# A change to a kernel

A Trainium2 kernel in Tile for eight cores. Each change is traced through the code before it is run; then its result is given, and at the end why.

## The inputs

From the reference program:

~~~python
kernel_name = 'mk_recurrent_d1_jaxref_r4_ee35cf'
_drawn_inputs = setup_float32
def setup_float32(seed: int=0):
    np.random.seed(seed)
    _w = jnp.asarray
    def _L0_attn_setup():
        import jax, jax.numpy as jnp
        import numpy as np
        N_HEADS = 16
        ROPE_BASE = 10000.0
        def _rope(x):
            B, L, H, Dh = x.shape
            half = Dh // 2
            inv_freq = 1.0 / ROPE_BASE ** (jnp.arange(0, half, dtype=jnp.float32) / half)
            ang = jnp.arange(L, dtype=jnp.float32)[:, None] * inv_freq[None, :]
            cos = jnp.concatenate([jnp.cos(ang), jnp.cos(ang)], axis=-1).astype(x.dtype)
            sin = jnp.concatenate([jnp.sin(ang), jnp.sin(ang)], axis=-1).astype(x.dtype)
            cos = cos[None, :, None, :]
            sin = sin[None, :, None, :]
            x1, x2 = (x[..., :half], x[..., half:])
            rot = jnp.concatenate([-x2, x1], axis=-1)
            return x * cos + rot * sin
        key = jax.random.key(0)
        k1, k2, k3 = jax.random.split(key, 3)
        B, L, D = (2, 512, 256)
        x = jax.random.normal(k1, (B, L, D), dtype=jnp.float32)
        w_qkv = jax.random.normal(k2, (3 * D, D), dtype=jnp.float32) * D ** (-0.5)
        w_out = jax.random.normal(k3, (D, D), dtype=jnp.float32) * D ** (-0.5)
        return {'x': x, 'w_qkv': w_qkv, 'w_out': w_out}
    _L0_attn_in = _L0_attn_setup()
    def _L0_ffn_setup():
        import jax, jax.numpy as jnp
        import numpy as np
        B, S, H, E, D = (4, 1024, 256, 8, 64)
        key = jax.random.key(0)
        k0, k1, k2, k3, k4 = jax.random.split(key, 5)
        scale_h = 1.0 / np.sqrt(H)
        scale_d = 1.0 / np.sqrt(D)
        return {'x': jax.random.normal(k0, (B, S, H), dtype=jnp.float32), 'gate_w': jax.random.normal(k1, (E, H), dtype=jnp.float32) * scale_h, 'wg': jax.random.normal(k2, (E, H, D), dtype=jnp.float32) * scale_h, 'wu': jax.random.normal(k3, (E, H, D), dtype=jnp.float32) * scale_h, 'wd': jax.random.normal(k4, (E, D, H), dtype=jnp.float32) * scale_d}
    _L0_ffn_in = _L0_ffn_setup()
    _d = {'L0_attn_x': _L0_attn_in['x'], 'L0_attn_w_qkv': _L0_attn_in['w_qkv'], 'L0_attn_w_out': _L0_attn_in['w_out'], 'L0_ffn_gate_w': _L0_ffn_in['gate_w'], 'L0_ffn_wg': _L0_ffn_in['wg'], 'L0_ffn_wu': _L0_ffn_in['wu'], 'L0_ffn_wd': _L0_ffn_in['wd']}
    _x0 = _d['L0_attn_x']
    _d['L0_attn_x'] = jax.random.normal(jax.random.fold_in(jax.random.key(0), 1), (2, 2048, 256), dtype=_x0.dtype)
    del _x0
    return _d
def setup_float32(seed=0):
    import zlib
    import numpy as np
    out = dict(_drawn_inputs(seed))
    spreads = {}
    factors = {}
    for name, (base, spread) in spreads.items():
        noise = np.random.default_rng([zlib.crc32(name.encode()), seed]).standard_normal(out[name].shape)
        drawn = base * np.exp(spread * noise) if base else spread * noise
        out[name] = jnp.asarray(drawn.astype(out[name].dtype))
    for name, factor in factors.items():
        out[name] = (out[name] * factor).astype(out[name].dtype)
    return out
def setup_inputs():
    return {k: jnp.asarray(v).astype(jnp.bfloat16) for k, v in setup_float32(0).items()}
~~~

## The kernel

This version passes the check below.

~~~python
import numpy as np
import ml_dtypes
import concourse.bass as bass
import concourse.tile as tile
from concourse import mybir
F32 = mybir.dt.float32
BF16 = mybir.dt.bfloat16
ALU = mybir.AluOpType
AF = mybir.ActivationFunctionType
AX = mybir.AxisListType
B, L, D = 2, 2048, 256
H, DH = 16, 16
E, FD = 8, 64
EPS = 1e-5
NCH = 4
RING = 3
RSUM_MIN, RSUM_MAX = 1e-36, 1e25
RUNS = [(0, 0, 512), (1, 0, 512), (2, 0, 256), (3, 0, 256), (2, 256, 256), (3, 256, 128), (3, 384, 64), (3, 448, 64)]
def input_shard_spec():
    return {"L0_attn_x": ("core_a", None, None)}
def _tables():
    half = DH // 2
    inv = (1.0 / np.float32(10000.0) ** (np.arange(half, dtype=np.float32) / half)).astype(np.float32)
    ang = np.arange(L, dtype=np.float32)[:, None] * inv[None, :]
    cos, sin = np.cos(ang), np.sin(ang)
    pos = np.arange(L).reshape(NCH, 128, 4).transpose(0, 2, 1).reshape(-1)
    c8, s8 = cos[pos].T, sin[pos].T
    c16, s16 = np.concatenate([c8, c8]), np.concatenate([s8, s8])
    tk = np.tile(np.concatenate([c16, s16]), (4, 1)).reshape(128, NCH, 512)
    cq = 0.25 * np.tile(np.concatenate([c16, c16]), (4, 1)).reshape(128, NCH, 512)
    sq = 0.25 * np.tile(np.concatenate([s16, s16]), (4, 1)).reshape(128, NCH, 512)
    tk = np.concatenate([tk, tk[:, :3]], axis=1)
    bf = ml_dtypes.bfloat16
    return tk.astype(bf), np.stack([cq, sq], axis=2).astype(bf)
def _expanders():
    keep = np.zeros((16, 16), np.float32)
    rot = np.zeros((16, 16), np.float32)
    for d in range(16):
        keep[d, d] = 1
    for d in range(8):
        rot[d + 8, d] = -1
        rot[d, d + 8] = 1
    out = np.zeros((4, 128, 128), np.float32)
    out[3] = np.eye(128)
    for h in range(4):
        for half in (0, 64):
            r, c = slice(half + h * 16, half + h * 16 + 16), h * 32
            for m, (a, b) in enumerate(((keep, keep), (rot, rot), (keep, rot))):
                out[m, r, c : c + 16] = a
                out[m, r, c + 16 : c + 32] = b
    return np.ascontiguousarray(out.transpose(1, 0, 2)).astype(ml_dtypes.bfloat16)
def _den_rows():
    sel = np.zeros((128, 260), np.float32)
    sel[:, 0:128] = np.eye(128)
    for m in range(128):
        sel[32 * (m // 32) + 16, 128 + m] = 1
    for h in range(4):
        sel[32 * h + 16, 256 + h] = 1
    return sel
def kernel(tc, ins, outs):
    nc = tc.nc
    x = ins["L0_attn_x"]
    wqkv, wout = ins["L0_attn_w_qkv"], ins["L0_attn_w_out"]
    gate, wg, wu, wd = (ins["L0_ffn_" + n] for n in ("gate_w", "wg", "wu", "wd"))
    out = outs[0]
    tk_np, cs_np = _tables()
    tk_d = nc.inline_tensor(tk_np, name="rope_k")
    cs_d = nc.inline_tensor(cs_np, name="rope_q")
    ex_d = nc.inline_tensor(_expanders(), name="expanders")
    sd_d = nc.inline_tensor(_den_rows(), name="den_rows")
    io_d = nc.inline_tensor(np.tile(np.arange(E, dtype=np.float32), (128, 4, 1)), name="iota_e")
    from contextlib import ExitStack
    with ExitStack() as es:
        const = es.enter_context(tc.sbuf_pool(name="const", bufs=1))
        work = es.enter_context(tc.sbuf_pool(name="work", bufs=2))
        pp = es.enter_context(tc.sbuf_pool(name="pp", bufs=6))
        ps_s = es.enter_context(tc.psum_pool(name="ps_s", bufs=RING))
        ps_o = es.enter_context(tc.psum_pool(name="ps_o", bufs=1))
        ps_m = es.enter_context(tc.psum_pool(name="ps_m", bufs=7 - 2 * RING))
        def misc(shape, dtype=F32):
            return ps_m.tile(shape, dtype, tag="m", name="m")
        pid = nc.sync.partition_id()
        xr = [const.tile([128, 4, 256], BF16, name=f"x{c}") for c in range(NCH)]
        w_sb = const.tile([128, 6, 256], BF16, name="w_sb")
        ex_sb = const.tile([128, 4, 128], BF16, name="ex_sb")
        ident = ex_sb[:, 3]
        tk = const.tile([128, NCH, 512], BF16, name="tk")
        cs = const.tile([128, 2, 512], BF16, name="cs")
        def load_x(c, ts=slice(0, 4)):
            off = nc.sync.snap(((pid + c) & 3) * 512)
            nc.sync.dma_start(
                out=xr[c][:, ts, :], in_=x[0, bass.ds(off, 512), :].rearrange("(p t) d -> p t d", t=4)[:, ts, :]
            )
        nc.scalar.dma_start(out=w_sb[:], in_=wqkv[:, :].rearrange("(b p) d -> p b d", p=128))
        load_x(0, slice(0, 2))
        load_x(0, slice(2, 4))
        nc.sync.dma_start(out=ex_sb[:], in_=ex_d[:, :, :])
        load_x(1)
        r = nc.sync.snap(pid & 3)
        nc.sync.dma_start(out=cs[:], in_=cs_d[:, bass.ds(r, 1), :, :].rearrange("p o a n -> p (o a) n"))
        nc.sync.dma_start(out=tk[:], in_=tk_d[:, bass.ds(r, NCH), :])
        for c in range(2, NCH):
            load_x(c)
        wout_sb = const.tile([128, 2, 256], BF16, name="wout_sb")
        nc.sync.dma_start(out=wout_sb[:], in_=wout[:, :].rearrange("(b p) d -> p b d", p=128))
        gate_sb = const.tile([E, 256], BF16, name="gate_sb")
        nc.sync.dma_start(out=gate_sb[:], in_=gate[:, :])
        iota = const.tile([128, 4, E], F32, name="iota")
        nc.sync.dma_start(out=iota[:], in_=io_d[:, :, :])
        selden = const.tile([128, 260], F32, name="selden")
        nc.sync.dma_start(out=selden[:], in_=sd_d[:, :])
        wg_sb = const.tile([128, 2, E, FD], BF16, name="wg_sb")
        wu_sb = const.tile([128, 2, E, FD], BF16, name="wu_sb")
        for kk in range(2):
            for src, dst in ((wg, wg_sb), (wu, wu_sb)):
                nc.sync.dma_start(
                    out=dst[:, kk], in_=src[:, kk * 128 : (kk + 1) * 128, :].rearrange("e p d -> p e d")
                )
        wd_sb = const.tile([128, 4, 256], BF16, name="wd_sb")
        nc.sync.dma_start(
            out=wd_sb[:], in_=wd[:, :, :].rearrange("e d h -> (e d) h").rearrange("(b p) h -> p b h", p=128)
        )
        mhalf = const.tile([128, 4], F32, name="mhalf")
        ones = const.tile([128, 512], BF16, name="ones")
        wx = [const.tile([128, 3, 2, 128], BF16, name=f"wx{g}") for g in range(4)]
        wvT = const.tile([128, 2, 256], BF16, name="wvT")
        woT = const.tile([128, 2, 256], BF16, name="woT")
        gwT = const.tile([128, 2, E], BF16, name="gwT")
        def expand_mm(g, ps, ms=range(3)):
            rows = slice(64 * (g % 2), 64 * (g % 2) + 64)
            for i, m in enumerate(ms):
                for kk in range(2):
                    nc.tensor.matmul(
                        ps[:, i, kk, :],
                        w_sb[rows, g // 2 + (2 if m == 2 else 0), kk * 128 : (kk + 1) * 128],
                        ex_sb[rows, m, :],
                        start=True,
                        stop=True,
                    )
        def expand(g):
            ps = ps_s.tile([128, 2, 512], F32, name="s")
            pv = ps[:].rearrange("p a (m k n) -> p (a m) k n", m=2, k=2)
            expand_mm(g, pv)
            return lambda: act_copy(wx[g][:], pv[:, 0:3])
        def expand_part(g, ms):
            ps = misc([128, len(ms), 2, 128])
            expand_mm(g, ps, ms)
            dve_copy(wx[g][:, ms.start : ms.stop], ps[:])
        def flip_mm(src, extra=0):
            bank = misc([128, 512])
            warm(extra, bank[:])
            ps = bank[:, 0:256].bitcast(BF16).rearrange("p (k n) -> p k n", k=2)
            for kk in range(2):
                for b in range(2):
                    nc.tensor.transpose(
                        ps[:, kk, b * 128 : (b + 1) * 128], src[:, b, kk * 128 : (kk + 1) * 128], ident
                    )
            return ps
        act_copy = lambda o, i: nc.scalar.copy(out=o, in_=i)
        dve_copy = lambda o, i: nc.vector.tensor_copy(out=o, in_=i)
        xnT = [const.tile([128, 2, 512], BF16, name=f"xnT{c}") for c in range(NCH)]
        va_all = const.tile([128, 16, H, 32], BF16, name="va")
        va = [va_all[:, 4 * c : 4 * c + 4] for c in range(NCH)]
        kT_all = const.tile([128, 4, NCH * 512], BF16, name="kT")
        kT = [[kT_all[:, g, c * 512 : c * 512 + 512] for c in range(NCH)] for g in range(4)]
        qT_all = const.tile([128, 4 * 512], BF16, name="qT")
        qT = [qT_all[:, g * 512 : g * 512 + 512] for g in range(4)]
        nmean0 = const.tile([128, 4], F32, name="nmean0")
        sts, mvs, rstds, xns = {}, {}, {}, {}
        def stats(c, ts=range(4)):
            if c not in sts:
                sts[c] = work.tile([128, 4, 6], F32, name="st")
            for t in ts:
                nc.vector.bn_stats(out=sts[c][:, t, :], in_=xr[c][:, t, :])
        def moments(c):
            st = sts.pop(c)
            mv = work.tile([128, 4, 2], F32, name="mv")
            for t in range(4):
                nc.vector.bn_aggr(out=mv[:, t, :], in_=st[:, t, :])
            nmean = work.tile([128, 4], F32, name="nmean")
            nc.vector.tensor_scalar(nmean[:], mv[:, :, 0], -1.0, None, ALU.mult)
            ve = work.tile([128, 4], F32, name="ve")
            rstd = work.tile([128, 4], F32, name="rstd")
            nc.gpsimd.tensor_scalar(ve[:], mv[:, :, 1], 1.0, EPS, ALU.mult, ALU.add)
            nc.gpsimd.tensor_tensor(out=rstd[:], in0=ve[:], in1=mhalf[:], op=ALU.pow)
            nmr = work.tile([128, 4], F32, name="nmr")
            nc.gpsimd.tensor_tensor(out=nmr[:], in0=nmean[:], in1=rstd[:], op=ALU.mult)
            rstds[c] = rstd, nmr
        mv0 = const.tile([128, 4, 2], F32, name="mv0")
        epst = const.tile([128, 1], F32, name="epst")
        mv1 = const.tile([128, 4, 2], F32, name="mv1")
        def stats_moments(c, mv, ts):
            st = work.tile([128, 4, 6], F32, name="st")
            for i, t in enumerate(ts):
                nc.vector.bn_stats(out=st[:, t, :], in_=xr[c][:, t, :])
                if i:
                    nc.vector.bn_aggr(out=mv[:, t - 1, :], in_=st[:, t - 1, :])
            nc.vector.bn_aggr(out=mv[:, ts[-1], :], in_=st[:, ts[-1], :])
        def root(var):
            std = work.tile([128, 4], F32, name="std")
            n = var.shape[1]
            nc.scalar.activation(std[:, 0:n], var, AF.Sqrt, bias=epst[:])
            return std[:, 0:n]
        def one_over(std):
            rstd = work.tile([128, 4], F32, name="rstd")
            nc.vector.reciprocal(rstd[:, 0 : std.shape[1]], std)
            return rstd
        xns[0] = [const.tile([128, 256], BF16, name=f"xn0_{t}") for t in range(4)]
        xns[1] = [const.tile([128, 256], BF16, name=f"xn1_{t}") for t in range(4)]
        nmean1 = const.tile([128, 4], F32, name="nmean1")
        def centred(c, t, rstd, eng=None):
            (eng or nc.gpsimd).tensor_scalar(
                xns[c][t][:], xr[c][:, t, :], (nmean0, nmean1)[c][:, t : t + 1], rstd, ALU.add, ALU.mult
            )
        def normed(c, engines="PPPP"):
            rstd, nmr = rstds.pop(c)
            xns[c] = xn = [const.tile([128, 256], BF16, name=f"xn{c}_{t}") for t in range(4)]
            for t in range(4):
                if engines[t] == "A":
                    nc.scalar.activation(
                        xn[t][:], xr[c][:, t, :], AF.Identity, bias=nmr[:, t : t + 1], scale=rstd[:, t : t + 1]
                    )
                else:
                    (nc.vector if engines[t] == "D" else nc.gpsimd).tensor_scalar(
                        xn[t][:], xr[c][:, t, :], rstd[:, t : t + 1], nmr[:, t : t + 1], ALU.mult, ALU.add
                    )
        def turn_mm(ps, xn, ts):
            for t in ts:
                for kk in range(2):
                    nc.tensor.transpose(
                        ps[:, kk, t * 128 : (t + 1) * 128], xn[t][:, kk * 128 : (kk + 1) * 128], ident
                    )
        def turn(c):
            ps = misc([128, 2, 512], BF16)
            turn_mm(ps, xns.pop(c), range(4))
            dve_copy(xnT[c][:], ps[:])
        def turn_first(spare):
            xn = xns.pop(0)
            ps = [misc([128, 2, 512], BF16), spare[:, 0:512].bitcast(BF16).rearrange("p (k n) -> p k n", k=2)]
            for i in range(2):
                turn_mm(ps[i], xn, (2 * i, 2 * i + 1))
            for i in range(2):
                cols = slice(i * 256, i * 256 + 256)
                dve_copy(xnT[0][:, :, cols], ps[i][:, :, cols])
        def project(dst, g, m, c):
            for kk in range(2):
                nc.tensor.matmul(dst, wx[g][:, m, kk, :], xnT[c][:, kk, :], start=kk == 0, stop=kk == 1)
        def keys(g, c):
            ps = misc([128, 512])
            project(ps[:], g, 2, c)
            nc.vector.tensor_tensor(out=kT[g][c], in0=ps[:], in1=tk[:, c, :], op=ALU.mult)
        qtmps = {}
        def query_half(g, i):
            if i == 0:
                qtmps[g] = work.tile([128, 2, 512], F32, name="qtmp")
            ps = misc([128, 512])
            project(ps[:], g, i, 0)
            nc.vector.tensor_tensor(out=qtmps[g][:, i], in0=ps[:], in1=cs[:, i, :], op=ALU.mult)
            if i == 1:
                tmp = qtmps.pop(g)
                nc.gpsimd.tensor_tensor(out=qT[g], in0=tmp[:, 0], in1=tmp[:, 1], op=ALU.add)
        def values_mm(ps, c, ts):
            for i, t in enumerate(ts):
                for kk in range(2):
                    nc.tensor.matmul(
                        ps[:, i, :],
                        xnT[c][:, kk, t * 128 : (t + 1) * 128],
                        wvT[:, kk, :],
                        start=kk == 0,
                        stop=kk == 1,
                    )
        def values_out(ps, c, t0, n):
            dve_copy(
                va[c][:, t0 : t0 + n, :, 0:16].rearrange("p t h d -> p (t h) d"),
                ps.rearrange("p t (h d) -> p (t h) d", d=16),
            )
        def values(c, t2):
            ps = misc([128, 2, 256])
            values_mm(ps, c, (2 * t2, 2 * t2 + 1))
            values_out(ps[:], c, 2 * t2, 2)
        xT = const.tile([128, 2, 512], BF16, name="xT")
        oneh = const.tile([128, 4, E], F32, name="oneh")
        gsil = const.tile([128, 4, 256], F32, name="gsil")
        def router0():
            bank = misc([128, 512])
            warm(1, bank[:])
            ps = bank[:, 0:E].bitcast(BF16).rearrange("p (k n) -> p k n", k=2)
            for kk in range(2):
                nc.tensor.transpose(ps[:, kk, :], gate_sb[:, kk * 128 : (kk + 1) * 128], ident[0:E, 0:E])
            dve_copy(gwT[:], ps)
        def router1():
            ps = misc([128, 2, 512], BF16)
            for t in range(4):
                for kk in range(2):
                    nc.tensor.transpose(
                        ps[:, kk, t * 128 : (t + 1) * 128], xr[0][:, t, kk * 128 : (kk + 1) * 128], ident
                    )
            dve_copy(xT[:], ps[:])
        def router2():
            ps = misc([128, 5, E])
            for kk in range(2):
                nc.tensor.matmul(ps[:, 4, :], ones[:, 0:128], gwT[:, kk, :], start=kk == 0, stop=kk == 1)
            for t in range(4):
                for kk in range(2):
                    nc.tensor.matmul(
                        ps[:, t, :],
                        xT[:, kk, t * 128 : (t + 1) * 128],
                        gwT[:, kk, :],
                        start=kk == 0,
                        stop=kk == 1,
                    )
            raw = work.tile([128, 5, E], F32, name="raw")
            dve_copy(raw[:], ps[:])
            lg = work.tile([128, 4, E], F32, name="lg")
            for t in range(4):
                nc.vector.scalar_tensor_tensor(
                    out=lg[:, t, :],
                    in0=raw[:, 4, :],
                    scalar=nmean0[:, t : t + 1],
                    in1=raw[:, t, :],
                    op0=ALU.mult,
                    op1=ALU.add,
                )
            mx = work.tile([128, 4], F32, name="mx")
            nc.vector.tensor_reduce(out=mx[:], in_=lg[:], axis=AX.X, op=ALU.max)
            eq = work.tile([128, 4, E], F32, name="eq")
            nc.vector.tensor_tensor(
                out=eq[:], in0=lg[:], in1=mx[:].unsqueeze(2).to_broadcast([128, 4, E]), op=ALU.is_equal
            )
            nc.vector.scalar_tensor_tensor(
                out=eq[:], in0=eq[:], scalar=-float(E), in1=iota[:], op0=ALU.mult, op1=ALU.add
            )
            nc.vector.tensor_reduce(out=mx[:], in_=eq[:], axis=AX.X, op=ALU.min)
            nc.vector.tensor_tensor(
                out=oneh[:], in0=eq[:], in1=mx[:].unsqueeze(2).to_broadcast([128, 4, E]), op=ALU.is_equal
            )
        rgs, its, itTs = {}, {}, {}
        def expert_in(t, w):
            ps = misc([128, E, FD])
            for kk in range(2):
                nc.tensor.matmul(ps[:], xnT[0][:, kk, t * 128 : (t + 1) * 128], w[:, kk], start=kk == 0, stop=kk == 1)
            return ps
        def expert0(t):
            pg = expert_in(t, wg_sb)
            rgs[t] = rg = work.tile([128, E, FD], BF16, name="rg")
            nc.vector.scalar_tensor_tensor(
                out=rg[:],
                in0=pg[:],
                scalar=0.0,
                in1=oneh[:, t, :].unsqueeze(2).to_broadcast([128, E, FD]),
                op0=ALU.max,
                op1=ALU.mult,
            )
        def expert1(t):
            pu = expert_in(t, wu_sb)
            rg = rgs.pop(t)
            ru = work.tile([128, E, FD], BF16, name="ru")
            nc.vector.tensor_tensor(out=ru[:], in0=rg[:], in1=pu[:], op=ALU.mult)
            its[t] = it = work.tile([128, E * FD], BF16, name="it")
            nc.gpsimd.tensor_tensor(
                out=it[:], in0=ru[:].rearrange("p e d -> p (e d)"), in1=rg[:].rearrange("p e d -> p (e d)"), op=ALU.mult
            )
        def expert2(t0):
            ps = misc([128, 2, 4, 128], BF16)
            for i in range(2):
                it = its.pop(t0 + i)
                for b in range(4):
                    nc.tensor.transpose(ps[:, i, b, :], it[:, b * 128 : (b + 1) * 128], ident)
            itTs[t0] = itT = work.tile([128, 2, 4, 128], BF16, name="itT")
            dve_copy(itT[:], ps[:])
        ymoe = const.tile([128, 4, 256], F32, name="ymoe")
        def expert3(t0):
            itT = itTs.pop(t0)
            py = misc([128, 2, 256])
            for i in range(2):
                for b in range(4):
                    nc.tensor.matmul(py[:, i, :], itT[:, i, b, :], wd_sb[:, b, :], start=b == 0, stop=b == 3)
            dve_copy(ymoe[:, t0 : t0 + 2, :], py[:])
        def silu():
            th = const.tile([128, 4, 256], F32, name="th")
            nc.scalar.activation(th[:], ymoe[:], AF.Tanh, scale=0.5)
            nc.vector.scalar_tensor_tensor(
                out=gsil[:], in0=th[:], scalar=1.0, in1=ymoe[:], op0=ALU.add, op1=ALU.mult
            )
        attT_all = const.tile([128, 2 * 512], BF16, name="attT")
        attT = [attT_all[:, m * 512 : m * 512 + 512] for m in range(2)]
        atts = const.tile([128, 2, 4, 2, 4, 16], BF16, name="atts")
        qab = const.tile([128, 2, 512], BF16, name="qab")
        def score_mm(s, g, q0, qw, banks, j, qs=None):
            qs = qs or [qT[g]]
            for n, q in enumerate(qs):
                for b, (kts, h) in enumerate(banks):
                    rows = slice(32 * h, 32 * h + 32)
                    c, t = divmod(kts[j], 4)
                    nc.tensor.matmul(
                        s[:, b, j * qw : (j + 1) * qw],
                        kT[g][c][rows, t * 128 : (t + 1) * 128],
                        q[rows, q0 : q0 + qw],
                        start=n == 0,
                        stop=n == len(qs) - 1,
                    )
        def exp_tile(s):
            p = pp.tile([128, 2, 512], BF16, name="p")
            nc.scalar.activation(p[:], s[:], AF.Exp)
            return p
        def mix_mm(o, p, g, qw, banks, j):
            for b, (kts, h) in enumerate(banks):
                c, t = divmod(kts[j], 4)
                nc.tensor.matmul(
                    o[32 * h : 32 * h + 32],
                    va[c][:, t, 4 * g + h, :],
                    p[:, b, j * qw : (j + 1) * qw],
                    start=kts[j] == 0,
                    stop=kts[j] == 15,
                    tile_position=(0, 32 * h),
                )
        def mix_turned(o, p, g, qw, banks, j):
            for b, (kts, h) in enumerate(banks):
                c, t = divmod(kts[j], 4)
                p0 = 64 * (h // 2)
                nc.tensor.matmul(
                    o[p0 : p0 + 64, h % 2, :],
                    p[:, b, j * qw : (j + 1) * qw],
                    va[c][:, t, 4 * g + h, :],
                    start=(kts[j], h % 2) == (0, 0),
                    stop=(kts[j], h % 2) == (15, 1),
                    tile_position=(0, p0),
                )
        oTs = {}
        rsum = const.tile([128, 4, 4, 4], F32, name="rsum")
        safe = const.tile([128, 8], BF16, name="safe")
        def in_range_few(i, rd):
            rows, n = slice(0, rd.shape[0]), rd.shape[1]
            hi = work.tile([128, n], F32, name="hi")
            nc.vector.tensor_scalar(hi[rows], rd, RSUM_MAX, None, ALU.is_le)
            nc.vector.scalar_tensor_tensor(
                out=safe[rows, i : i + n], in0=rd, scalar=RSUM_MIN, in1=hi[rows], op0=ALU.is_ge, op1=ALU.mult
            )
        def in_range():
            hi = work.tile([128, 1], F32, name="hi")
            lo = work.tile([128, 1], F32, name="lo")
            rd = rsum[:].rearrange("p g t h -> p (g t h)")
            nc.vector.tensor_reduce(out=hi[:], in_=rd, axis=AX.X, op=ALU.max)
            nc.vector.tensor_reduce(out=lo[:], in_=rd, axis=AX.X, op=ALU.min)
            nc.vector.tensor_scalar(hi[:], hi[:], RSUM_MAX, None, ALU.is_le)
            nc.vector.scalar_tensor_tensor(
                out=safe[:, 0:1], in0=lo[:], scalar=RSUM_MIN, in1=hi[:], op0=ALU.is_ge, op1=ALU.mult
            )
        def close_copy(o, g, q0, qw):
            oTs[g, q0] = oT = work.tile([128, qw], F32, name="oT")
            dve_copy(oT[:], o)
        def close_div(g, q0, qw, extra=0):
            oT = oTs.pop((g, q0))
            nq, n = max(qw // 128, 1), min(qw, 128)
            rows = slice(0, n)
            bank = misc([128, 512])[:]
            warm(extra, bank)
            ps = bank[rows, 0 : nq * 128].rearrange("p (t h d) -> p t h d", t=nq, h=4)
            for t in range(nq):
                nc.tensor.transpose(
                    ps[:, t].rearrange("p h d -> p (h d)"), oT[:, t * 128 : t * 128 + n], selden[:, 0:128]
                )
            rd = rsum[rows, g, q0 // 128 : q0 // 128 + nq, :]
            nc.vector.reciprocal(rd, ps[:, :, :, 16])
            nc.vector.tensor_tensor(
                out=atts[rows, g // 2, q0 // 128 : q0 // 128 + nq, g % 2],
                in0=ps[:, :, :, 0:16],
                in1=rd.unsqueeze(3).to_broadcast([n, nq, 4, 16]),
                op=ALU.mult,
            )
            return rd
        def close_turn(m, q0, qw, extra=0):
            bank = misc([128, 512])[:]
            warm(extra, bank)
            ps = bank[:, 0:256].bitcast(BF16)
            n = min(qw, 128)
            for t in range(max(qw // 128, 1)):
                nc.tensor.transpose(
                    ps[:, t * 128 : t * 128 + n],
                    atts[0:n, m, q0 // 128 + t].rearrange("p g h d -> p (g h d)"),
                    ident[0:n, 0:n],
                )
            dve_copy(attT[m][:, q0 : q0 + qw], ps[:, 0:qw])
        def turn_half():
            bank = misc([128, 512])[:]
            warm(2, bank)
            ps = bank[0:64, 0:32].bitcast(BF16)
            rows = slice(64, 128)
            nc.tensor.transpose(
                ps, atts[rows, 1, 3, 0].rearrange("p h d -> p (h d)"), ident[rows, rows], tile_position=(64, 0)
            )
            dve_copy(attT[1][0:64, 448:512], ps)
        def close_last(o):
            rd = work.tile([128, 2], F32, name="rd2")
            nc.vector.reciprocal(rd[:], o[:, :, 16])
            at = work.tile([128, 2, 16], BF16, name="at")
            nc.vector.tensor_tensor(
                out=at[:], in0=o[:, :, 0:16], in1=rd[:].unsqueeze(2).to_broadcast([128, 2, 16]), op=ALU.mult
            )
            in_range_few(1, rd[:])
            ps = ps_s.tile([128, 2, 1024], BF16, tag="s", name="s")
            for p0 in (0, 64):
                rows, c0 = slice(p0, p0 + 64), 64 + p0 // 2
                nc.tensor.transpose(
                    ps[c0 : c0 + 32, 0, 0:64],
                    at[rows].rearrange("p h d -> p (h d)"),
                    ident[rows, rows],
                    tile_position=(p0, c0),
                )
            dve_copy(attT[1][64:128, 448:512], ps[64:128, 0, 0:64])
        fin = [const.tile([128, nt, 256], BF16, name=f"fin{i}") for i, nt in enumerate((2, 1, 1))]
        fin.append(const.tile([128, 1, 264], BF16, name="fin3"))
        pys = {}
        def out_mm(q0, n, ms=range(2)):
            t, p0 = divmod(q0, 128)
            for m in ms:
                nc.tensor.matmul(
                    pys[t][p0 : p0 + n],
                    attT[m][:, q0 : q0 + n],
                    woT[:, m, :],
                    start=m == 0,
                    stop=m == 1,
                    tile_position=(0, p0),
                )
        def out_sum(q0, n):
            t, rows = q0 // 128, slice(q0 % 128, q0 % 128 + n)
            i, k = {0: (0, 0), 128: (0, 1), 256: (1, 0), 384: (2, 0), 448: (3, 0)}[q0]
            sg = work.tile([128, 256], BF16, name="sg")
            nc.vector.tensor_tensor(out=sg[rows], in0=pys[t][rows], in1=gsil[rows, t, :], op=ALU.mult)
            nc.vector.tensor_tensor(out=fin[i][rows, k, 0:256], in0=sg[rows], in1=xr[0][rows, t, :], op=ALU.add)
        def finish(q0, n, extra=0):
            bank = misc([128, 512])
            warm(extra, bank[:])
            pys[q0 // 128] = bank[:, 0:256]
            out_mm(q0, n)
            out_sum(q0, n)
        every = [const.tile([128, 8, 256 * nt], BF16, name=f"every{i}") for i, nt in enumerate((2, 1, 1))]
        every.append(const.tile([128, 8, 264], BF16, name="every3"))
        def gather():
            parts = []
            for i, (q0, qw) in enumerate(((0, 256), (256, 128), (384, 64), (448, 64))):
                t0, nt = q0 // 128, max(1, qw // 128)
                rows = slice(q0 % 128, q0 % 128 + min(qw, 128))
                mine = fin[i][rows].rearrange("p t d -> p (t d)")
                parts.append((every[i][rows], mine, rows, slice(t0, t0 + nt)))
            with tc.collective(
                replica_groups=[list(range(8))], shared_outs=[dst for dst, _, _, _ in parts], sems=len(parts)
            ) as cc:
                for sem, (dst, mine, _, _) in zip(cc.sems, parts):
                    cc.remote_dma_broadcast_einops(dst, mine, remote_sem=sem, repeat="R p f -> S p R f")
                for sem, (dst, _, _, _) in zip(cc.sems, parts):
                    cc.wait_inc(sem, 16, acquire=[dst])
            for dst, _, rows, ts in parts:
                nt = ts.stop - ts.start
                nc.sync.dma_start(
                    out=out[:, :, :].rearrange("b (r p t) d -> p (b r) t d", r=4, t=4)[rows, :, ts, :],
                    in_=dst[:, :, 0 : nt * 256].rearrange("p r (t d) -> p r t d", d=256),
                )
        hmask = const.tile([128, 4], F32, name="hmask")
        at_all = const.tile([128, 2 * 4 * 128], BF16, name="at_all")
        def slow_head(qs, ks, vs):
            ss = [ps_s.tile([128, 2, 512], F32, name="s") for _ in range(2)]
            nmx = work.tile([128, 3], F32, name="nmx")
            for c in range(NCH):
                nc.tensor.matmul(
                    ss[c // 2][:, c % 2, :], qs[:], ks[:, c * 512 : c * 512 + 512], start=True, stop=True
                )
            for j in range(2):
                nc.vector.tensor_reduce(
                    out=nmx[:, j : j + 1], in_=ss[j][:].rearrange("p a n -> p (a n)"), axis=AX.X, op=ALU.max
                )
            nc.vector.tensor_tensor(out=nmx[:, 2:3], in0=nmx[:, 0:1], in1=nmx[:, 1:2], op=ALU.max)
            nc.vector.tensor_scalar(nmx[:, 2:3], nmx[:, 2:3], -1.0, None, ALU.mult)
            o = ps_o.tile([128, 32], F32, tag="o", name="o")
            for j in range(2):
                p = pp.tile([128, 2, 512], BF16, name="p")
                nc.scalar.activation(p[:], ss[j][:], AF.Exp, bias=nmx[:, 2:3])
                pt = misc([128, 8, 128], BF16)
                for k in range(8):
                    nc.tensor.transpose(pt[:, k, :], p[:, k // 4, (k % 4) * 128 : (k % 4) * 128 + 128], ident)
                pts = work.tile([128, 8, 128], BF16, name="pts")
                dve_copy(pts[:], pt[:])
                for k in range(8):
                    kt = 8 * j + k
                    nc.tensor.matmul(o[:], pts[:, k, :], vs[:, kt, :], start=kt == 0, stop=kt == 15)
            rd = work.tile([128, 1], F32, name="rd1")
            nc.vector.reciprocal(rd[:], o[:, 16:17])
            at = work.tile([128, 16], BF16, name="at1")
            nc.vector.tensor_scalar(at[:], o[:, 0:16], rd[:], None, ALU.mult)
            return at
        def slow_path():
            with tc.For_i(0, 64, 1) as i:
                qs = work.tile([128, 128], BF16, name="qs")
                ks = work.tile([128, NCH * 512], BF16, name="ks")
                vs = work.tile([128, 16, 32], BF16, name="vs")
                nc.gpsimd.tensor_tensor(
                    out=qs[:],
                    in0=qT_all[:, bass.ds((i & 60) * 32, 128)],
                    in1=hmask[:, bass.ds(i & 3, 1)].to_broadcast([128, 128]),
                    op=ALU.mult,
                )
                nc.gpsimd.tensor_copy(
                    out=ks[:], in_=kT_all[:].rearrange("p g n -> p (g n)")[:, bass.ds((i & 48) * 128, NCH * 512)]
                )
                nc.gpsimd.tensor_copy(
                    out=vs[:],
                    in_=va_all[:].rearrange("p t h d -> p t (h d)")[:, :, bass.ds((i & 48) * 8 + (i & 3) * 32, 32)],
                )
                at = slow_head(qs, ks, vs)
                nc.gpsimd.tensor_copy(
                    out=at_all[:, bass.ds((i & 32) * 16 + (i & 12) * 32 + (i & 16) * 4 + (i & 3) * 16, 16)], in_=at[:]
                )
            with tc.For_i(0, 8, 1) as i:
                at = work.tile([128, 128], BF16, name="at2")
                nc.gpsimd.tensor_copy(out=at[:], in_=at_all[:, bass.ds(i * 128, 128)])
                ps = misc([128, 128], BF16)
                nc.tensor.transpose(ps[:], at[:], ident)
                turned = work.tile([128, 128], BF16, name="turned")
                dve_copy(turned[:], ps[:])
                nc.gpsimd.tensor_copy(out=attT_all[:, bass.ds(i * 128, 128)], in_=turned[:])
            for q0, n in ((0, 128), (128, 128), (256, 128), (384, 64), (448, 64)):
                finish(q0, n)
            gather()
        def later(f, *args):
            return lambda: f(*args)
        def warm(n, ps=None):
            if ps is None:
                ps = misc([128, 512])[:]
            for _ in range(n):
                nc.tensor.matmul(ps, ones[:, 0:128], ones[:], start=True, stop=True)
        ET = mybir.EngineType
        es.enter_context(tc.manual_schedule(engines={ET.PE, ET.DVE, ET.Pool, ET.Activation}))
        nc.gpsimd.memset(ones[:], 1.0)
        nc.gpsimd.memset(epst[:], EPS)
        nc.gpsimd.memset(mhalf[:], -0.5)
        nc.gpsimd.memset(rsum[:, 3, 3, :], 1.0)
        nc.gpsimd.memset(safe[:], 1.0)
        for c in range(NCH):
            nc.gpsimd.memset(va[c][:, :, :, 16:32], 1.0)
        junk = const.tile([128, 2], F32, name="junk")
        nc.scalar.activation(junk[:, 0:1], epst[:], AF.Sqrt)
        warm(9)
        copies = [expand(0), expand(1)]
        wv_ps = flip_mm(w_sb[:, 4:6, :])
        stats_moments(0, mv0, range(4))
        std = root(mv0[:, :, 1])
        nc.gpsimd.tensor_scalar(nmean0[:], mv0[:, :, 0], -1.0, 0.0, ALU.mult, ALU.add)
        act_copy(wvT[:], wv_ps)
        spare = ps_s.tile([128, 1024], F32, tag="s", name="s")
        warm(3, spare[:, 0:512])
        for f in copies:
            f()
        stats_moments(1, mv1, range(1))
        rstd = one_over(std)
        for t in range(4):
            centred(0, t, rstd[:, t : t + 1], nc.vector if t < 3 else None)
        turn_first(spare)
        copy2 = expand(2)
        copy2()
        stats_moments(1, mv1, range(1, 3))
        std = root(mv1[:, 0:3, 1])
        nc.scalar.activation(junk[:, 1:2], epst[:], AF.Exp)
        nc.gpsimd.tensor_scalar(nmean1[:, 0:3], mv1[:, 0:3, 0], -1.0, 0.0, ALU.mult, ALU.add)
        qps = [ps_s.tile([128, 2, 512], F32, name="s")[:, 0] for _ in range(2)]
        kps = misc([128, 512])
        project(qps[0], 0, 0, 0)
        project(qps[1], 0, 1, 0)
        project(kps[:], 0, 2, 0)
        vps = ps_s.tile([128, 2, 256], F32, tag="s", name="s")
        values_mm(vps, 0, range(2))
        nc.vector.tensor_tensor(out=qab[:, 0], in0=qps[0], in1=cs[:, 0, :], op=ALU.mult)
        rstd = one_over(std)
        for t in range(3):
            centred(1, t, rstd[:, t : t + 1])
        nc.vector.tensor_tensor(out=qab[:, 1], in0=qps[1], in1=cs[:, 1, :], op=ALU.mult)
        for cols in (slice(0, 128), slice(128, 512)):
            nc.vector.tensor_tensor(out=kT[0][0][:, cols], in0=kps[:, cols], in1=tk[:, 0, cols], op=ALU.mult)
        values_out(vps[:], 0, 0, 2)
        stats_moments(1, mv1, range(3, 4))
        nc.gpsimd.tensor_scalar(nmean1[:, 3:4], mv1[:, 3:4, 0], -1.0, 0.0, ALU.mult, ALU.add)
        ve = work.tile([128, 4], F32, name="ve")
        rstd = work.tile([128, 4], F32, name="rstd")
        nc.gpsimd.tensor_scalar(ve[:, 0:1], mv1[:, 3:4, 1], 1.0, EPS, ALU.mult, ALU.add)
        nc.gpsimd.tensor_tensor(out=rstd[:, 0:1], in0=ve[:, 0:1], in1=mhalf[:, 0:1], op=ALU.pow)
        centred(1, 3, rstd[:, 0:1])
        def wo_flip():
            nc.vector.tensor_scalar(woT[:], flip_mm(wout_sb, 2), 0.5, None, ALU.mult)
        def k(g, c):
            return later(keys, g, c)
        def q(g, i):
            return later(query_half, g, i)
        def v(c, t2):
            return later(values, c, t2)
        def e(n, t):
            return later((expert0, expert1, expert2, expert3)[n], t)
        def n(c):
            return later(turn, c)
        def div(*args):
            return later(close_div, *args)
        def back(*args):
            return later(close_turn, *args)
        hot = later(warm, 2)
        def fin_mm(q0):
            return later(finish, q0, 128, 1)
        side = [[n(1)], [k(0, 1)], [v(1, 0)], [n(2)], [v(1, 1)], [k(0, 2)], [n(3)], [v(2, 0)]]
        side += [[k(0, 3)], [v(2, 1)], [q(1, 0)], [v(3, 0)], [q(1, 1)], [v(3, 1)], [k(1, 1)], [router0, router1]]
        side += [[div(0, 0, 512, 2)], [later(expand_part, 3, range(2))], [router2], [k(1, 2)]]
        side += [[k(1, 3)], [e(0, 0)], [e(1, 0)], [e(0, 1)], [q(2, 0)], [q(2, 1)], [later(expand_part, 3, range(2, 3))], [k(2, 0)]]
        side += [[e(1, 1)], [k(2, 1)], [k(2, 2)], [k(2, 3)]]
        side += [[div(1, 0, 512)], [q(3, 0)], [q(3, 1)], [e(2, 0)]]
        side += [[k(3, 0)], [k(3, 1)], [e(0, 2)], [k(3, 2)]]
        side += [[div(2, 0, 256, 2)], [e(1, 2)], [k(3, 3)], [e(0, 3)], [e(1, 3)], [e(3, 0)], [e(2, 2)], [e(3, 2)]]
        side += [[div(3, 0, 256, 2)], [back(1, 0, 256, 4)], [wo_flip], [back(0, 0, 512, 1)], [fin_mm(0)], [fin_mm(128)], [hot], [hot]]
        side += [[div(2, 256, 256, 2)], [turn_half], [hot], [div(3, 256, 128, 2)]]
        tiles = []
        for g, q0, qw in RUNS:
            nkb = 512 // qw
            tl = [
                (g, q0, qw, [(list(range(m * nkb, (m + 1) * nkb)), h) for h in (hh, hh + 1)])
                for m in range(16 // nkb)
                for hh in (0, 2)
            ]
            if q0 == 448:
                tl = [(*t[:3], [(t[3][0][0], h) for h in hs]) for t, hs in zip(tl, ((0, 2), (1, 3), (0, 2), (1, 3)))]
            tiles += [(*t, i == 0, i >= len(tl) - 2) for i, t in enumerate(tl)]
        def tail1():
            in_range()
            in_range_few(3, close_div(3, 384, 64, 2)[:, 0])
        def tail2():
            pys[3] = misc([128, 256])
            out_mm(384, 64)
            out_mm(448, 64, (0,))
            out_sum(384, 64)
        o = None
        side += [[fin_mm(256)], [tail1], [], []]
        scored = {}
        def score(ids):
            ids = [i for i in ids if i < len(tiles)]
            for i in ids:
                scored[i] = ps_s.tile([128, 2, 512], F32, name="s")
            for i in ids:
                g, q0, qw, banks, _, _ = tiles[i]
                for j in range(512 // qw):
                    score_mm(scored[i], g, q0, qw, banks, j, [qab[:, 0], qab[:, 1]] if i < 5 else None)
        score([0, 1])
        values(0, 1)
        nc.gpsimd.tensor_tensor(out=qT[0], in0=qab[:, 0], in1=qab[:, 1], op=ALU.add)
        score([2])
        keys(1, 0)
        stats(2, range(2))
        for i in range(0, len(tiles), 2):
            b = i // 2
            g, q0, qw, banks, opens, closes = tiles[i]
            p = [exp_tile(scored.pop(i)), exp_tile(scored.pop(i + 1))]
            if b == 49:
                silu()
            score([i + 3, i + 4])
            if b == 60:
                close_turn(1, 256, 128)
            if b == 62:
                close_turn(1, 384, 64)
            if opens:
                o = ps_o.tile([128, qw] if b < 62 else [128, 2, 32], F32, tag="o", name="o")[:]
            if b < 62:
                for j in range(512 // qw):
                    for kk in range(2):
                        mix_mm(o, p[kk], g, qw, tiles[i + kk][3], j)
            else:
                for kk in range(2):
                    for j in range(512 // qw):
                        mix_turned(o, p[kk], g, qw, tiles[i + kk][3], j)
                    if (b, kk) == (62, 0):
                        tail2()
            if closes and b < 63:
                close_copy(o, g, q0, qw)
            for f in side[b]:
                f()
            if b == 0:
                stats(2, (2, 3))
                moments(2)
                normed(2)
            if b == 1:
                stats(3)
                moments(3)
                normed(3)
                nc.gpsimd.memset(hmask[:], 0.0)
                for h in range(4):
                    nc.gpsimd.memset(hmask[32 * h : 32 * h + 32, h : h + 1], 1.0)
        close_last(o)
        count = ps_s.tile([128, 2, 512], F32, name="s")
        nc.tensor.matmul(count[:, 0, 0:8], ones[:, 0:128], safe[:], start=True, stop=True)
        out_mm(448, 64, (1,))
        nc.vector.tensor_scalar(fin[3][64:128, 0, 256:264], count[64:128, 0, 0:8], 127.5, None, ALU.is_ge)
        out_sum(448, 64)
        gather()
        worst = const.tile([128, 1], BF16, name="worst")
        nc.vector.tensor_reduce(out=worst[64:128], in_=every[3][64:128, :, 256:264], axis=AX.XY, op=ALU.min)
        nc.tensor.matmul(count[0:1, 1, 0:1], worst[64:128], ones[64:128, 0:1], start=True, stop=True)
        unsafe = const.tile([128, 1], mybir.dt.int32, name="unsafe")
        nc.vector.tensor_scalar(unsafe[0:1], count[0:1, 1, 0:1], 63.5, None, ALU.is_lt)
        flag = nc.values_load(unsafe[0:1], min_val=0, max_val=1)
        with tc.If(flag > 0, preferred_fallthrough_block=False):
            slow_path()
~~~

## The check

Each version is built for the chip and then run in the instruction-level simulator with its race detector on. The run must end, and the outputs must be finite and agree with the reference within bounds. A version can fail by a data race, a semaphore race, a deadlock, NaN or inf, wrong values, a read of memory that it has not written, or a refusal by the build. The simulator fills memory that was never written with NaN and refuses most reads of bytes that still belong to an earlier tile. Tile gives a tile its slot at its first write; tiles of one tag take their slots in the order in which the code first writes them, while other ready work may be reordered; a deadlock over slots is found when the kernel is built.

## Change 1, to the kernel above

~~~diff
--- before.py
+++ after.py
@@ -242,9 +242,9 @@
             for i in range(2):
                 cols = slice(i * 256, i * 256 + 256)
                 dve_copy(xnT[0][:, :, cols], ps[i][:, :, cols])
-        def project(dst, g, m, c):
+        def project(dst, g, m, c, cols=slice(0, 512)):
             for kk in range(2):
-                nc.tensor.matmul(dst, wx[g][:, m, kk, :], xnT[c][:, kk, :], start=kk == 0, stop=kk == 1)
+                nc.tensor.matmul(dst, wx[g][:, m, kk, :], xnT[c][:, kk, cols], start=kk == 0, stop=kk == 1)
         def keys(g, c):
             ps = misc([128, 512])
             project(ps[:], g, 2, c)
@@ -403,14 +403,15 @@
             p = pp.tile([128, 2, 512], BF16, name="p")
             nc.scalar.activation(p[:], s[:], AF.Exp)
             return p
-        def mix_mm(o, p, g, qw, banks, j):
+        def mix_mm(o, p, g, q0, qw, banks, j):
+            cols = slice(q0, q0 + qw) if g == 0 else slice(0, qw)
             for b, (kts, h) in enumerate(banks):
                 c, t = divmod(kts[j], 4)
                 nc.tensor.matmul(
-                    o[32 * h : 32 * h + 32],
+                    o[32 * h : 32 * h + 32, cols],
                     va[c][:, t, 4 * g + h, :],
                     p[:, b, j * qw : (j + 1) * qw],
-                    start=kts[j] == 0,
+                    start=kts[j] == 0 and (g, q0) != (0, 256),
                     stop=kts[j] == 15,
                     tile_position=(0, 32 * h),
                 )
@@ -655,36 +656,48 @@
         for t in range(4):
             centred(0, t, rstd[:, t : t + 1], nc.vector if t < 3 else None)
         turn_first(spare)
-        copy2 = expand(2)
-        copy2()
-        stats_moments(1, mv1, range(1, 3))
-        std = root(mv1[:, 0:3, 1])
+        stats_moments(1, mv1, range(1, 2))
+        std = root(mv1[:, 0:2, 1])
         nc.scalar.activation(junk[:, 1:2], epst[:], AF.Exp)
-        nc.gpsimd.tensor_scalar(nmean1[:, 0:3], mv1[:, 0:3, 0], -1.0, 0.0, ALU.mult, ALU.add)
-        qps = [ps_s.tile([128, 2, 512], F32, name="s")[:, 0] for _ in range(2)]
-        kps = misc([128, 512])
-        project(qps[0], 0, 0, 0)
-        project(qps[1], 0, 1, 0)
-        project(kps[:], 0, 2, 0)
-        vps = ps_s.tile([128, 2, 256], F32, tag="s", name="s")
-        values_mm(vps, 0, range(2))
-        nc.vector.tensor_tensor(out=qab[:, 0], in0=qps[0], in1=cs[:, 0, :], op=ALU.mult)
-        rstd = one_over(std)
-        for t in range(3):
-            centred(1, t, rstd[:, t : t + 1])
-        nc.vector.tensor_tensor(out=qab[:, 1], in0=qps[1], in1=cs[:, 1, :], op=ALU.mult)
-        for cols in (slice(0, 128), slice(128, 512)):
-            nc.vector.tensor_tensor(out=kT[0][0][:, cols], in0=kps[:, cols], in1=tk[:, 0, cols], op=ALU.mult)
-        values_out(vps[:], 0, 0, 2)
-        stats_moments(1, mv1, range(3, 4))
-        nc.gpsimd.tensor_scalar(nmean1[:, 3:4], mv1[:, 3:4, 0], -1.0, 0.0, ALU.mult, ALU.add)
-        ve = work.tile([128, 4], F32, name="ve")
-        rstd = work.tile([128, 4], F32, name="rstd")
-        nc.gpsimd.tensor_scalar(ve[:, 0:1], mv1[:, 3:4, 1], 1.0, EPS, ALU.mult, ALU.add)
-        nc.gpsimd.tensor_tensor(out=rstd[:, 0:1], in0=ve[:, 0:1], in1=mhalf[:, 0:1], op=ALU.pow)
-        centred(1, 3, rstd[:, 0:1])
+        nc.gpsimd.tensor_scalar(nmean1[:, 0:2], mv1[:, 0:2, 0], -1.0, 0.0, ALU.mult, ALU.add)
+        def rope(dst, ps, table):
+            nc.vector.tensor_tensor(out=dst, in0=ps, in1=table, op=ALU.mult)
+        halves = [slice(0, 256), slice(256, 512)]
+        qps = [ps_s.tile([128, 2, 512], F32, name="s")[:, 0, 0:256] for _ in range(2)]
+        kps = misc([128, 256])
+        for m, ps in enumerate((*qps, kps[:])):
+            project(ps, 0, m, 0, halves[0])
+        for i in range(2):
+            rope(qab[:, i, halves[0]], qps[i], cs[:, i, halves[0]])
+        rope(kT[0][0][:, halves[0]], kps[:], tk[:, 0, halves[0]])
+        def chunk1():
+            rstd = one_over(std)
+            for t in range(2):
+                centred(1, t, rstd[:, t : t + 1])
+            stats_moments(1, mv1, range(2, 4))
+            nc.gpsimd.tensor_scalar(nmean1[:, 2:4], mv1[:, 2:4, 0], -1.0, 0.0, ALU.mult, ALU.add)
+            ve = work.tile([128, 4], F32, name="ve")
+            rstd = work.tile([128, 4], F32, name="rstd")
+            nc.gpsimd.tensor_scalar(ve[:, 0:2], mv1[:, 2:4, 1], 1.0, EPS, ALU.mult, ALU.add)
+            nc.gpsimd.tensor_tensor(out=rstd[:, 0:2], in0=ve[:, 0:2], in1=mhalf[:, 0:2], op=ALU.pow)
+            for t in range(2):
+                centred(1, 2 + t, rstd[:, t : t + 1])
+        def second_half():
+            qps = ps_s.tile([128, 2, 512], F32, name="s")
+            kps = misc([128, 256])
+            for m, ps in enumerate((qps[:, 0, 0:256], qps[:, 1, 0:256], kps[:])):
+                project(ps, 0, m, 0, halves[1])
+            for i in range(2):
+                rope(qab[:, i, halves[1]], qps[:, i, 0:256], cs[:, i, halves[1]])
+            rope(kT[0][0][:, halves[1]], kps[:], tk[:, 0, halves[1]])
         def wo_flip():
             nc.vector.tensor_scalar(woT[:], flip_mm(wout_sb, 2), 0.5, None, ALU.mult)
+        def expand_keys():
+            ps = misc([128, 2, 2, 128])
+            for i, g in enumerate((2, 3)):
+                expand_mm(g, ps[:, i : i + 1], range(2, 3))
+            for i, g in enumerate((2, 3)):
+                dve_copy(wx[g][:, 2], ps[:, i])
         def k(g, c):
             return later(keys, g, c)
         def q(g, i):
@@ -704,13 +717,13 @@
             return later(finish, q0, 128, 1)
         side = [[n(1)], [k(0, 1)], [v(1, 0)], [n(2)], [v(1, 1)], [k(0, 2)], [n(3)], [v(2, 0)]]
         side += [[k(0, 3)], [v(2, 1)], [q(1, 0)], [v(3, 0)], [q(1, 1)], [v(3, 1)], [k(1, 1)], [router0, router1]]
-        side += [[div(0, 0, 512, 2)], [later(expand_part, 3, range(2))], [router2], [k(1, 2)]]
-        side += [[k(1, 3)], [e(0, 0)], [e(1, 0)], [e(0, 1)], [q(2, 0)], [q(2, 1)], [later(expand_part, 3, range(2, 3))], [k(2, 0)]]
-        side += [[e(1, 1)], [k(2, 1)], [k(2, 2)], [k(2, 3)]]
-        side += [[div(1, 0, 512)], [q(3, 0)], [q(3, 1)], [e(2, 0)]]
-        side += [[k(3, 0)], [k(3, 1)], [e(0, 2)], [k(3, 2)]]
-        side += [[div(2, 0, 256, 2)], [e(1, 2)], [k(3, 3)], [e(0, 3)], [e(1, 3)], [e(3, 0)], [e(2, 2)], [e(3, 2)]]
-        side += [[div(3, 0, 256, 2)], [back(1, 0, 256, 4)], [wo_flip], [back(0, 0, 512, 1)], [fin_mm(0)], [fin_mm(128)], [hot], [hot]]
+        x2a, x3a = (later(expand_part, g, range(2)) for g in (2, 3))
+        side += [[div(0, 0, 512, 2)], [x2a], [router2, wo_flip], [k(1, 2)], [k(1, 3)], [expand_keys], [e(0, 0)], [e(1, 0)]]
+        side += [[q(2, 0)], [q(2, 1)], [e(0, 1)], [k(2, 0)], [x3a], [k(2, 1)], [k(2, 2)], [k(2, 3)]]
+        side += [[div(1, 0, 512)], [q(3, 0)], [q(3, 1)], [e(1, 1)], [k(3, 0)], [k(3, 1)], [e(0, 2)], [k(3, 2)]]
+        side += [[div(2, 0, 256, 2)], [e(2, 0)], [k(3, 3)], [e(1, 2)], [e(0, 3)], [e(1, 3)], [e(3, 0)], [e(2, 2)]]
+        side += [[div(3, 0, 256, 2)], [back(1, 0, 256, 4)], [e(3, 2)], [back(0, 0, 512, 2)]]
+        side += [[fin_mm(0)], [fin_mm(128)], [hot], [hot]]
         side += [[div(2, 256, 256, 2)], [turn_half], [hot], [div(3, 256, 128, 2)]]
         tiles = []
         for g, q0, qw in RUNS:
@@ -720,6 +733,8 @@
                 for m in range(16 // nkb)
                 for hh in (0, 2)
             ]
+            if g == 0:
+                tl[0:4] = [(0, qh, 256, [([0, 1], h) for h in (hh, hh + 1)]) for qh in (0, 256) for hh in (0, 2)]
             if q0 == 448:
                 tl = [(*t[:3], [(t[3][0][0], h) for h in hs]) for t, hs in zip(tl, ((0, 2), (1, 3), (0, 2), (1, 3)))]
             tiles += [(*t, i == 0, i >= len(tl) - 2) for i, t in enumerate(tl)]
@@ -743,6 +758,9 @@
                 for j in range(512 // qw):
                     score_mm(scored[i], g, q0, qw, banks, j, [qab[:, 0], qab[:, 1]] if i < 5 else None)
         score([0, 1])
+        chunk1()
+        second_half()
+        values(0, 0)
         values(0, 1)
         nc.gpsimd.tensor_tensor(out=qT[0], in0=qab[:, 0], in1=qab[:, 1], op=ALU.add)
         score([2])
@@ -752,7 +770,7 @@
             b = i // 2
             g, q0, qw, banks, opens, closes = tiles[i]
             p = [exp_tile(scored.pop(i)), exp_tile(scored.pop(i + 1))]
-            if b == 49:
+            if b == 52:
                 silu()
             score([i + 3, i + 4])
             if b == 60:
@@ -760,11 +778,11 @@
             if b == 62:
                 close_turn(1, 384, 64)
             if opens:
-                o = ps_o.tile([128, qw] if b < 62 else [128, 2, 32], F32, tag="o", name="o")[:]
+                o = ps_o.tile([128, qw if b else 512] if b < 62 else [128, 2, 32], F32, tag="o", name="o")[:]
             if b < 62:
                 for j in range(512 // qw):
                     for kk in range(2):
-                        mix_mm(o, p[kk], g, qw, tiles[i + kk][3], j)
+                        mix_mm(o, p[kk], g, q0, qw, tiles[i + kk][3], j)
             else:
                 for kk in range(2):
                     for j in range(512 // qw):
~~~

### Trace

1. The diff in order, without judgement.
- `project` gains `cols`, a column slice of `xnT[c]`.
- `mix_mm` gains `q0`. It writes `o[32h:32h+32, cols]` and has a new `start` rule (`ps_o`, one bank).
- The prologue drops `expand(2)`, the full-width q/k projections and the early values. It adds half-width `qps`/`kps`, `rope`, `chunk1` and `second_half` (`ps_s` tag s, `ps_m` tag m, `qab`, `kT`, `mv1`, `nmean1`).
- `expand_keys` is new: one misc tile `[128, 2, 2, 128]` that fills `wx[2][:, 2]` and `wx[3][:, 2]`.
- The `side` lists are rearranged. `x2a` and `x3a` fill m 0 and 1 of `wx[2]` and `wx[3]`, and `wo_flip` moves early.
- The first four g=0 tiles become 256 queries by two key blocks.
- `chunk1`, `second_half` and `values(0, 0)` follow `score([0, 1])`. `silu` moves to b 52. The first `o` is 512 wide.

2. `project` with `cols`: the default keeps old callers unchanged. The new calls write `[128, 256]` fp32, 1024 bytes, within one bank, and `xnT[0]` columns 0:512 were already copied by `turn_first`. Closed.

3. Does `start=kts[j] == 0 and (g, q0) != (0, 256)` add onto stale data? At b=0, tiles 0 and 1 (q0=0) start at key block 0 for heads 0 to 3. The Trainium skill's PSUM page says a first matmul clears the written bits of the whole 2 KiB bank on the quadrants written. Each head owns one quadrant, so columns 256:512 are clear too. At b=1, key block 0 on columns 256:512 meets clear bits and overwrites, then block 1 adds. From tile 4 (key block 2, q0=0, qw=512) `cols` is 0:512 and everything adds, up to block 15. The four replaced tiles covered blocks 0 and 1 at 512 columns, so coverage is equal. At b=16 `o` is `[128, qw]` again, and non-g=0 runs use `slice(0, qw)`. The sums are right.

4. Prologue values. Tiles 0 and 1 read `qab` columns 0:256 and `kT[0][0]` columns 0:256, all written by the three first-half `rope` calls. Tile 2 (q0=256) is scored after `second_half`, which writes columns 256:512 of both. Tile 4 reads key columns 256:384, also written. Tiles below 5 use `qab`; tile 5 uses `qT[0]`, whose add follows both halves. `values(0, 0)` and `values(0, 1)` fill `va` blocks 0 to 3 before b=0 mixes 0 and 1.

5. Chunk 1 statistics: token group 0 is done by `range(1)`, 1 by `range(1, 2)`, and 2 and 3 in `chunk1`. `std` covers two columns and is read by the two `centred` calls. Pool then uses `nmean1[:, 2:4]`, `ve[:, 0:2]` and `rstd[:, 0:2]`, each written first. Three `rstd` tiles share two slots; the third takes the slot of the one used for chunk 0, whose readers precede it. Closed.

6. Slots of tag s (three): expand 0, expand 1, spare; two `qps`; s0, s1; second `qps`; s2. s0 takes spare's slot after `turn_first`, s1 the first `qps` after its rope, the second-half tile the other `qps`, and s2 whichever frees after the DVE ropes. DVE reaches those ropes after `chunk1`, which needs no later PE work. The single misc slot goes kps, second kps, values, each evacuated by DVE in order. No cycle appears.

7. `side` length: 16 + 8 + 8 + 8 + 8 + 4 + 4 + 4 + 4 = 64 entries, matching 128 tiles in pairs. First reads:
- `wx[2]` m 0 and 1 come at b 17, `q(2, 0)` at 24; key weights come at 21, `k(2, 0)` at 27; tile 64 is scored at b 30.
- `x3a` at 28, `q(3, 0)` at 33, `k(3, 0)` at 36; tile 80 is scored at b 38. `k(3, 3)` at 42 precedes tile 92 at b 44.
- `k(1, 2)` at 19 precedes tile 48 at b 22; `k(1, 3)` at 20 precedes tile 56 at b 26.
Every writer precedes its reader.

8. Experts: `oneh` at 18, e(0,0) at 22; e(2,0) at 41 after e(1,1) at 35; e(3,0) at 46; e(2,2) at 47 after e(1,3) at 45; e(3,2) at 50. `silu` at 52 reads complete `ymoe`, and `fin_mm(0)` follows at 52. At most two `rg`, `it` or `itT` tiles live at once. `wo_flip` at 18 precedes `woT`'s first use. Closed.

9. `expand_keys`, operand by operand. `misc([128, 2, 2, 128])` is 2 × 2 × 128 × 4 = 2048 bytes, exactly one bank. `expand_mm` sets `rows = slice(64 * (g % 2), 64 * (g % 2) + 64)`, so g=2 contracts SBUF partitions 0:64 and g=3 partitions 64:128. The PE sequence is:
- g=2, kk=0: row tile at 0, columns 0:128 of the bank, 128 output partitions.
- g=2, kk=1: row tile at 0, columns 128:256.
- g=3, kk=0: row tile at 64, columns 256:384, same bank, same four quadrants.
- g=3, kk=1: row tile at 64, columns 384:512.

10. Does anything keep the second and third apart? Both DVE copies come after all four matmuls, and no other PE instruction stands between. The TensorE page states that matmuls on different row groups run concurrently, starting a few ns apart, though completion stays in order. The PSUM page says different row tiles may not access one bank at the same time, that software must order them, and that such a pair in one bank × quadrant raises a collision at four or more fp32 columns; here there are 128. Tile gives two TensorE instructions queue order only, which does not cover different row tiles.

11. Could disjoint columns or quadrants save it? Disjoint columns do not, since collision goes by bank and quadrant, and M=128 covers all four quadrants for both. Earlier uses differ in substance: `expand` and `expand_part` put one g, hence one row tile, in a tile; `score_mm` gives each bank one head; `close_last` uses two row tiles but quadrants 64:96 and 96:128. The new function is the only place that mixes two row tiles of one tiling mode in one bank and quadrant.

12. Weighing: accumulation, first writes, slots and schedule all close. The single fault is the adjacent g=2 and g=3 matmuls at b=21, present on every schedule because PE order is fixed. It should surface as an unordered pair of PSUM writes, a bank conflict, before any value comparison. The remaining doubt is whether the detector models row-tile overlap between two TensorE writes.

Verdict before the run: it fails with a data race (chance of passing: 13 in 100).

### Result

The version failed with a data race.

~~~text
concourse.bass_interp.WorkerRaceCondition: Worker process crashed during simulation: 1 (exit code 1), 2 (exit code 1), 3 (exit code 1), 4 (exit code 1), 5 (exit code 1), 6 (exit code 1), 7 (exit code 1), 8 (exit code 1)
Worker 1 raised bass_rust.PsumBankConflict: PSUM bank conflict (core 0): PE WRITE(m_914) and the earlier PE WRITE(m_914) both use PSUM bank 7, partitions 0-31, and nothing orders them: the earlier instruction is PE instruction #750 and engine PE is only synchronized with PE instructions through #730. PSUM collision: two Tensor Engine matmuls from different row tiles (stationary operands at SBUF partitions 0 and 64, tiling mode 64x128) write the same PSUM bank quadrant (partitions 0-127 and 0-127) without ordering. The PE array runs different row tiles of one tiling mode concurrently; on trn2 t [cut]
Prior Instruction I-916 :  PE Matmult out=[dt.float32@m_914_set+128:[[512, 128], [1, 128]]] in=[dt.bfloat16@ex_sb_119_set+256:[[512, 64], [1, 128]], dt.bfloat16@w_sb_118_set+896:[[1536, 64], [1, 128]]] start_tensor_calc=True stop_tensor_calc=True tile_size=(64, 128) tile_position=(0, 0) ldweights=False  layer=timed_kernel
Current Instruction I-917 :  PE Matmult out=[dt.float32@m_914_set+256:[[512, 128], [1, 128]]] in=[dt.bfloat16@ex_sb_119_set+33024:[[512, 64], [1, 128]], dt.bfloat16@w_sb_118_set+99072:[[1536, 64], [1, 128]]] start_tensor_calc=True stop_tensor_calc=True tile_size=(64, 128) tile_position=(64, 0) ldweights=False  layer=timed_kernel
Prior Instruction Traceback:
File "kernel.py", line 795, in kernel
f()
File "kernel.py", line 698, in expand_keys
expand_mm(g, ps[:, i : i + 1], range(2, 3))
File "kernel.py", line 133, in expand_mm
nc.tensor.matmul(
~~~

## Trying a fix

Steps 9 to 11 found this fault: I-916 (`m_914_set+128`, `tile_position=(0, 0)`) is the g=2, kk=1 matmul; I-917 (`m_914_set+256`, `tile_position=(64, 0)`) is the g=3, kk=0 matmul. Both are in bank 7, and PE is synchronized only through #730, before #750.

~~~diff
--- before.py
+++ after.py
@@ -694,9 +694,6 @@
             nc.vector.tensor_scalar(woT[:], flip_mm(wout_sb, 2), 0.5, None, ALU.mult)
         def expand_keys():
-            ps = misc([128, 2, 2, 128])
-            for i, g in enumerate((2, 3)):
-                expand_mm(g, ps[:, i : i + 1], range(2, 3))
-            for i, g in enumerate((2, 3)):
-                dve_copy(wx[g][:, 2], ps[:, i])
+            for g in (2, 3):
+                expand_part(g, range(2, 3))
         def k(g, c):
             return later(keys, g, c)
~~~

Each g now has its own misc tile. With one misc slot, g=3's first matmul waits for the DVE copy of g=2, which waits for both g=2 matmuls, so the row tiles are ordered. That copy needs no later PE work, so no slot cycle arises. Both `wx` slices are still written at b=21, before b=27. A fault hidden after b=21 remains the risk; recounting the side lists finds none. Chance of passing: 90 in 100.

The patched version passed the check.

The patched version passed the check; it was not run on a chip. The run confirms that one misc tile per g cures the fault: the same four matmuls remain, now with a DVE copy between the row tiles. It gives up the packing of both key expansions into one bank and lets PE wait for that copy. The rest of the change stays, and the printed lines show no other place to mend.

## Why change 1 failed

The deciding rule is in the message and in the Trainium skill's PSUM page: two row tiles may not write one bank and quadrant at once, and software must order them. Before the change, each g was expanded into a PSUM tile of its own, which kept the two row tiles apart.

A chip would be harmed: the PSUM page measured error 1004 for such writes at four or more fp32 columns per matmul; here there are 128. This kernel on a chip: not run.

The trace in hindsight. The forecast before the first run was right. Steps 9 and 10 decided it: they found the row tiles, the shared bank and the very pair that the message prints. One detail of step 5 is wrong without consequence: the two `centred` calls read `rstd`, which `one_over(std)` makes, not `std` itself. The result settles step 12's doubt: the detector does model two TensorE writes from different row tiles. The pass of the patched version, which keeps the 256-query tiles, the new `start` rule and the split prologue, agrees in the simulator with what steps 3 to 6 conclude. Step 6's exact slot choices rest on Tile's allocation and are not printed.

To carry over. When a change packs the results of several matmuls into one PSUM tile, check the start partition of each matmul's SBUF operands: writes from different row tiles of one tiling mode into one bank and quadrant need an ordering, even at disjoint columns.
